# A change to a kernel

A Trainium2 kernel in Tile for eight cores. Each change is traced through the code before it is run; then its result is given, and at the end why.

## The inputs

From the reference program:

~~~python
kernel_name = 'mk_seq_preln_d1_jaxref_r8_60642f'
_drawn_inputs = setup_float32
def setup_float32(seed: int=0):
    np.random.seed(seed)
    _w = jnp.asarray
    def _L0_attn_setup():
        import jax, jax.numpy as jnp
        import numpy as np
        COSINE_SIM_SCALE = 8.0
        LN_EPS = 1e-05
        HEADS = 8
        def _l2norm(t, eps=1e-12):
            return t * jax.lax.rsqrt(jnp.sum(t * t, axis=-1, keepdims=True) + eps)
        key = jax.random.key(0)
        k1, k2, k3 = jax.random.split(key, 3)
        b, n, dim = (2, 256, 128)
        inner = 64
        return {'x': jax.random.normal(k1, (b, n, dim), dtype=jnp.float32), 'ln_w': jnp.ones((dim,), dtype=jnp.float32), 'ln_b': jnp.zeros((dim,), dtype=jnp.float32), 'w_qkv': jax.random.normal(k2, (dim, 3 * inner), dtype=jnp.float32) * 0.02, 'w_out': jax.random.normal(k3, (inner, dim), dtype=jnp.float32) * 0.02}
    _L0_attn_in = _L0_attn_setup()
    def _L0_ffn_setup():
        import jax, jax.numpy as jnp
        import numpy as np
        D, H, O, E, TOPK = (128, 512, 128, 8, 2)
        B, S = (4, 128)
        key = jax.random.key(0)
        ks = jax.random.split(key, 12)
        std = 0.02
        return {'hidden_states': jax.random.normal(ks[0], (B, S, D), dtype=jnp.float32), 'norm_weight': jnp.ones((D,), dtype=jnp.float32), 'router_w': jax.random.normal(ks[1], (E, D), dtype=jnp.float32) * std, 'sw1': jax.random.normal(ks[2], (D, H), dtype=jnp.float32) * (1.0 / np.sqrt(D)), 'sb1': jnp.zeros((H,), dtype=jnp.float32), 'sw2': jax.random.normal(ks[3], (H, O), dtype=jnp.float32) * (1.0 / np.sqrt(H)), 'sb2': jnp.zeros((O,), dtype=jnp.float32), 'ew1': jax.random.normal(ks[4], (E, D, H), dtype=jnp.float32) * (1.0 / np.sqrt(D)), 'eb1': jnp.zeros((E, H), dtype=jnp.float32), 'ew2': jax.random.normal(ks[5], (E, H, O), dtype=jnp.float32) * (1.0 / np.sqrt(H)), 'eb2': jnp.zeros((E, O), dtype=jnp.float32)}
    _L0_ffn_in = _L0_ffn_setup()
    _d = {'L0_attn_x': _L0_attn_in['x'], 'L0_attn_ln_w': _L0_attn_in['ln_w'], 'L0_attn_ln_b': _L0_attn_in['ln_b'], 'L0_attn_w_qkv': _L0_attn_in['w_qkv'], 'L0_attn_w_out': _L0_attn_in['w_out'], 'L0_ffn_norm_weight': _L0_ffn_in['norm_weight'], 'L0_ffn_router_w': _L0_ffn_in['router_w'], 'L0_ffn_sw1': _L0_ffn_in['sw1'], 'L0_ffn_sb1': _L0_ffn_in['sb1'], 'L0_ffn_sw2': _L0_ffn_in['sw2'], 'L0_ffn_sb2': _L0_ffn_in['sb2'], 'L0_ffn_ew1': _L0_ffn_in['ew1'], 'L0_ffn_eb1': _L0_ffn_in['eb1'], 'L0_ffn_ew2': _L0_ffn_in['ew2'], 'L0_ffn_eb2': _L0_ffn_in['eb2']}
    _x0 = _d['L0_attn_x']
    _d['L0_attn_x'] = jax.random.normal(jax.random.fold_in(jax.random.key(0), 1), (32, 256, 128), dtype=_x0.dtype)
    del _x0
    return _d
def setup_float32(seed=0):
    import zlib
    import numpy as np
    out = dict(_drawn_inputs(seed))
    spreads = {'L0_attn_ln_w': (1.0, 0.2),
     'L0_attn_ln_b': (0.0, 0.277),
     'L0_ffn_norm_weight': (1.0, 0.2),
     'L0_ffn_sb1': (0.0, 0.1),
     'L0_ffn_sb2': (0.0, 0.1),
     'L0_ffn_eb1': (0.0, 0.1),
     'L0_ffn_eb2': (0.0, 0.1)}
    factors = {}
    for name, (base, spread) in spreads.items():
        noise = np.random.default_rng([zlib.crc32(name.encode()), seed]).standard_normal(out[name].shape)
        drawn = base * np.exp(spread * noise) if base else spread * noise
        out[name] = jnp.asarray(drawn.astype(out[name].dtype))
    for name, factor in factors.items():
        out[name] = (out[name] * factor).astype(out[name].dtype)
    return out
def setup_inputs():
    return {k: jnp.asarray(v).astype(jnp.bfloat16) for k, v in setup_float32(0).items()}
~~~

## The kernel

This version passes the check below.

~~~python
from concourse import mybir
import concourse.bass as bass
from concourse.masks import make_identity
ACT = mybir.ActivationFunctionType
ALU = mybir.AluOpType
AX = mybir.AxisListType
F32 = mybir.dt.float32
BF = mybir.dt.bfloat16
LIMIT = 1.5
def input_shard_spec():
    return {"L0_attn_x": (("core_a", "core_b", "hbm"), None, None)}
class Buf:
    def __init__(self, make=None, ring=None):
        self.make, self.ring = make, ring
        self.writers, self.readers = [], []
        self.t = None
        self.before = None
class Op:
    __slots__ = ("ready", "opts", "deps", "bufs", "new", "prio", "lat", "start", "end", "eng", "fn", "order", "step", "user")
class Plan:
    def __init__(self):
        self.ops, self.free, self.ring_log, self.dma_free = [], {}, {}, 0.0
        self.slots = {}
    def op(self, opts, prio, r=(), w=(), after=(), lat=0.2, order=(), step=None):
        o = Op()
        o.opts, o.prio, o.lat, o.start, o.ready = opts, prio, lat, None, 0.0
        deps = set(after)
        o.new = []
        for b in r:
            deps.update(b.writers)
        for b in w:
            deps.update(b.readers)
            if not b.writers and b.make is not None:
                o.new.append(b)
        for b in r:
            b.readers.append(o)
        for b in w:
            b.writers.append(o)
        o.deps, o.bufs, o.order, o.step, o.user = deps, list(r) + list(w), list(order), step, (prio if prio >= 1000 else 0)
        self.ops.append(o)
        return o
    def run(self, t0, floor=None):
        todo, self.ops = self.ops, []
        for k in (floor or {}):
            self.free[k] = max(self.free.get(k, t0), floor[k])
        waiting = list(todo)
        order = []
        below = {o: 0.0 for o in todo}
        indeg, succ = {o: 0 for o in todo}, {o: [] for o in todo}
        for o in todo:
            for d in o.deps | set(o.order):
                if d in below:
                    succ[d].append(o)
                    indeg[o] += 1
        ready, topo = [o for o in todo if not indeg[o]], []
        while ready:
            o = ready.pop()
            topo.append(o)
            for n in succ[o]:
                indeg[n] -= 1
                if not indeg[n]:
                    ready.append(n)
        for o in reversed(topo):
            dur = min(d for _, d, _ in o.opts)
            for n in succ[o]:
                below[o] = max(below[o], below[n] + (o.step if o.step is not None and o in n.order else o.lat))
            below[o] += dur
            o.prio = -below[o] + o.user
        while waiting:
            cand = []
            for o in waiting:
                est = t0
                ok = all(d.start is not None for d in o.order)
                if not ok:
                    continue
                for d in o.deps:
                    if d.start is None:
                        ok = False
                        break
                    est = max(est, d.end + d.lat, d.ready)
                if not ok:
                    continue
                for b in o.new:
                    if b.ring is None:
                        continue
                    log = self.ring_log.setdefault(b.ring, [])
                    n = self.slots[b.ring]
                    if len(log) >= n:
                        for u in log[-n].writers + log[-n].readers:
                            if u.start is None:
                                ok = False
                                break
                            est = max(est, u.end + 0.2)
                    if not ok:
                        break
                if not ok:
                    continue
                best = None
                for eng, dur, fn in o.opts:
                    s = max([est] + [self.free.get(e, t0) for e in eng])
                    if best is None or s + dur < best[0] - 1e-9:
                        best = (s + dur, s, eng, dur, fn)
                cand.append((best, o))
            assert cand, "plan is stuck"
            first = min(cand, key=lambda c: (c[0][1], c[1].prio))
            (_, s0, e0, d0, _), _ = first
            pick = first
            for c in cand:
                if set(c[0][2]) & set(e0) and c[1].prio < pick[1].prio and c[0][1] <= s0 + 0.3 * d0:
                    pick = c
            (end, s, eng, dur, fn), o = pick
            o.start, o.end, o.eng, o.fn = s, end, eng, fn
            for e in eng:
                self.free[e] = end
            for b in o.new:
                if b.ring is not None:
                    self.ring_log[b.ring].append(b)
            waiting.remove(o)
            order.append(o)
            for b in o.new:
                b.t = b.make()
            fn()
        return max(o.end for o in order)
def kernel(tc, ins, outs):
    nc = tc.nc
    out = outs[0]
    x_d = ins["L0_attn_x"]
    P, D, H, E, NB = 128, 128, 512, 8, 4
    NE = E + 1
    EPS = 1e-5
    import contextlib
    with contextlib.ExitStack() as st:
        cp = st.enter_context(tc.sbuf_pool(name="const", bufs=1))
        hp = st.enter_context(tc.sbuf_pool(name="hid", bufs=5))
        fb = st.enter_context(tc.sbuf_pool(name="fall", bufs=2))
        dp = st.enter_context(tc.tile_pool(name="dram", bufs=NB, space=bass.MemoryType.DRAM))
        pools = {"s": (st.enter_context(tc.psum_pool(name="ps_s", bufs=2)), 2),
                 "a": (st.enter_context(tc.psum_pool(name="ps_a", bufs=2)), 2),
                 "h": (st.enter_context(tc.psum_pool(name="ps_h", bufs=3)), 3),
                 "y": (st.enter_context(tc.psum_pool(name="ps_y", bufs=1)), 1)}
        pl = Plan()
        for k, (_, n) in pools.items():
            pl.slots[k] = n
        pl.slots["hid"] = 5
        uid = [0]
        def sb(shape, dt, nm):
            uid[0] += 1
            nm = f"{nm}_{uid[0]}"
            return Buf(lambda: cp.tile(shape, dt, name=nm))
        def ps(shape, dt, nm, tag):
            pool = pools[tag][0]
            return Buf(lambda: pool.tile(shape, dt, name=nm, tag=tag), ring=tag)
        def mm(cols, n=1, ghz=1.95):
            return n * max(cols / ghz / 1e3, 0.03)
        x_sb = cp.tile([P, NB, 2, D], BF, name="x_sb")
        rowa = cp.tile([2, D], BF, name="rowa")
        rowb = cp.tile([1 + E, D], BF, name="rowb")
        wqkv = cp.tile([D, 192], BF, name="wqkv")
        w1r = cp.tile([D, NE, H], BF, name="w1r")
        w2 = cp.tile([P, NE, 4, D], BF, name="w2")
        wout = cp.tile([P, D], BF, name="wout")
        b2 = cp.tile([P, D], BF, name="b2")
        ident = cp.tile([P, P], BF, name="ident")
        X = [Buf() for _ in range(NB)]
        LNR, WQ, NWR, W1S, W2S, WO, B2, ID, KON, MASK, SEL = (Buf() for _ in range(11))
        W1R = [Buf() for _ in range(NE)]
        dma_t, hw_t, last_load = [0.0], [0.7], {}
        def load(eng, dst, src, us, w):
            hw_t[0] += 0.37
            start = max(dma_t[0], hw_t[0])
            dma_t[0] = start + us
            e = nc.sync if eng == "S" else nc.scalar
            def go():
                e.dma_start(out=dst, in_=src)
            o = pl.op([(eng, 0.37 if eng == "S" else 0.73, go)], 0, w=w, order=last_load.get(eng, ()))
            last_load[eng] = [o]
            o.ready = start + us + 0.95
            return o
        load("S", x_sb[:, 0, :, :], x_d[0, :, :].rearrange("(t p) d -> p t d", p=P), 0.37, [X[0]])
        load("A", rowa[0:1, :], ins["L0_attn_ln_w"][:].unsqueeze(0), 0.0, [LNR])
        load("A", rowa[1:2, :], ins["L0_attn_ln_b"][:].unsqueeze(0), 0.0, [LNR])
        pl.op([("A", 1.3, lambda: nc.scalar.preload_act_table_set("natural_log_exp_and_others"))], 0)
        load("S", x_sb[:, 1, :, :], x_d[1, :, :].rearrange("(t p) d -> p t d", p=P), 0.37, [X[1]])
        load("S", wqkv[:], ins["L0_attn_w_qkv"][:, :], 0.27, [WQ])
        for b in range(2, NB):
            load("S", x_sb[:, b, :, :], x_d[b, :, :].rearrange("(t p) d -> p t d", p=P), 0.37, [X[b]])
        load("S", rowb[E:E + 1, :], ins["L0_ffn_norm_weight"][:].unsqueeze(0), 0.0, [NWR])
        load("S", w1r[:, 0, :], ins["L0_ffn_sw1"][:, :], 0.37, [W1R[0]])
        load("S", rowb[0:E, :], ins["L0_ffn_router_w"][:, :], 0.0, [NWR])
        for e in range(0, E, 2):
            load("S", w1r[:, 1 + e:3 + e, :], ins["L0_ffn_ew1"][e:e + 2, :, :].rearrange("e d h -> d e h"), 0.8, W1R[1 + e:3 + e])
        ZW = Buf()
        def zero_pads():
            nc.gpsimd.memset(wout[:], 0.0)
            nc.gpsimd.memset(b2[:], 0.0)
        pl.op([("G", 0.35, lambda: make_identity(nc, ident[:]))], 0, w=[ID])
        pl.op([("G", 0.3, zero_pads)], 0, w=[ZW])
        o = load("S", wout[0:64, :], ins["L0_attn_w_out"][:, :], 0.1, [WO])
        o.deps.update(ZW.writers)
        load("S", w2[:, 0, :, :], ins["L0_ffn_sw2"][:, :].rearrange("(c p) o -> p c o", c=4), 0.73, [W2S])
        for e in range(0, E, 4):
            load("S", w2[:, 1 + e:5 + e, :, :].rearrange("p e c o -> p (e c) o"), ins["L0_ffn_ew2"][e:e + 4, :, :].rearrange("e (c p) o -> p (e c) o", c=4), 2.9, [W2S])
        o = load("S", b2[0:E, :], ins["L0_ffn_eb2"][:, :], 0.0, [B2])
        o.deps.update(ZW.writers)
        o = load("S", b2[E:E + 1, :], ins["L0_ffn_sb2"][:].unsqueeze(0), 0.0, [B2])
        o.deps.update(ZW.writers)
        epsc = cp.tile([P, 3], F32, name="epsc")
        id0 = cp.tile([P, 1], F32, name="id0")
        onesf = cp.tile([P, 1], F32, name="onesf")
        maskf = cp.tile([P, P], F32, name="maskf")
        sel = cp.tile([E, E, P], BF, name="sel")
        def consts():
            nc.gpsimd.memset(epsc[:, 0:1], EPS * EPS)
            nc.gpsimd.memset(epsc[:, 1:2], 1e-12)
            nc.gpsimd.memset(epsc[:, 2:3], 1e-8 * EPS)
            nc.gpsimd.memset(onesf[:], 1.0)
            nc.gpsimd.tensor_copy(out=id0[:], in_=ident[:, 0:1])
        pl.op([("G", 0.3, consts)], 0, w=[KON], r=[ID])
        qkp, vaug, combp, onp, p16, m16, vh = [], [], [], [], [], [], []
        for i in range(NB):
            qkp.append(cp.tile([P, 2, 2, 8, 32], BF, name=f"qkp{i}"))
            vaug.append(cp.tile([P, 2, 8, 9], BF, name=f"vaug{i}"))
            combp.append(cp.tile([P, 2, P], BF, name=f"combp{i}"))
            onp.append(cp.tile([P, 2, P], BF, name=f"onp{i}"))
            p16.append(cp.tile([P, 2, 16], F32, name=f"p16{i}"))
            m16.append(cp.tile([P, 2, 8], F32, name=f"m16{i}"))
            vh.append(cp.tile([P, 2, D], BF, name=f"vh{i}"))
        ZQ = [Buf() for _ in range(NB)]
        ZO = [Buf() for _ in range(NB)]
        def zero_q(eng, i):
            eng.memset(qkp[i][:], 0.0)
            eng.memset(qkp[i][:, :, 0, :, 8:9], -1.0)
            eng.memset(qkp[i][:, :, 1, :, 8:9], 1.0)
            eng.memset(vaug[i][:, :, :, 8:9], 1.0)
        def zero_o(i):
            nc.gpsimd.memset(onp[i][:], 0.0)
            nc.gpsimd.memset(p16[i][:], 0.0)
            nc.gpsimd.memset(m16[i][:], 0.0)
            nc.gpsimd.memset(vh[i][:, :, 0:1], 1.0)
            nc.gpsimd.memset(combp[i][:], 0.0)
            nc.gpsimd.memset(combp[i][:, :, E:E + 1], 1.0)
        def mask():
            nc.gpsimd.memset(maskf[:], 0.0)
            nc.gpsimd.affine_select(out=maskf[:], in_=maskf[:], pattern=[[-1, P]], compare_op=ALU.is_ge, fill=-1e30, base=0,
                                    channel_multiplier=1)
        for i in range(NB):
            if i < 3:
                pl.op([("D", 0.65, lambda i=i: zero_q(nc.vector, i))], 1, w=[ZQ[i]])
            else:
                pl.op([("G", 1.1, lambda i=i: zero_q(nc.gpsimd, i))], 1, w=[ZQ[i]])
        for i in range(NB):
            pl.op([("G", 0.75, lambda i=i: zero_o(i))], 22 + 16 * i, w=[ZO[i]])
        pl.op([("G", 0.5, mask)], 3, w=[MASK])
        pl.op([("G", 1.0, lambda: nc.gpsimd.tensor_copy(out=sel[:], in_=ident[0:E, 0:E].unsqueeze(2).to_broadcast([E, E, P])))],
              23, w=[SEL], r=[ID])
        lncol = cp.tile([P, 2], F32, name="lncol")
        nrcol = cp.tile([P, 1 + E], F32, name="nrcol")
        cT = cp.tile([P, P], BF, name="cT")
        cTf = cp.tile([P, P], F32, name="cTf")
        rhl = cp.tile([P, 2, E], BF, name="rhl")
        wor = cp.tile([P, 2, E], BF, name="wor")
        woT = cp.tile([P, P], BF, name="woT")
        w1 = cp.tile([D, NE, 4, P], BF, name="w1")
        LN, NR, CT, CTF, RHL, WOR, WOT = (Buf() for _ in range(7))
        W1, W1Z = [Buf() for _ in range(NE)], [Buf() for _ in range(NE)]
        v = ps([P, 2], BF, "lnps", "a")
        pl.op([("T", 0.1, lambda v=v: nc.tensor.transpose(v.t[:], rowa[:], ident[0:2, 0:2]))], 5, r=[LNR, ID], w=[v])
        pl.op([("D", 0.08, lambda v=v: nc.vector.tensor_copy(out=lncol[:], in_=v.t[:]))], 5, r=[v], w=[LN])
        v = ps([P, 10], BF, "nrps", "h")
        pl.op([("T", 0.1, lambda v=v: nc.tensor.transpose(v.t[:, 0:1 + E], rowb[:], ident[0:1 + E, 0:1 + E]))], 39, r=[NWR, ID], w=[v])
        pl.op([("D", 0.08, lambda v=v: nc.vector.tensor_copy(out=nrcol[:], in_=v.t[:, 0:1 + E]))], 39, r=[v], w=[NR])
        nwc = nrcol[:, E:E + 1]
        pl.op([("D", 0.16, lambda: nc.vector.tensor_scalar(cT[:], ident[:], id0[:], nwc, ALU.subtract, ALU.mult))], 39, r=[NR, KON, ID], w=[CT])
        def split(src, dst):
            nc.vector.tensor_scalar(dst[:, 0, :], src[:], -1.0, None, ALU.mult)
            nc.vector.scalar_tensor_tensor(dst[:, 1, :], src[:], -1.0, dst[:, 0, :], ALU.mult, ALU.subtract)
        def split_pos(src, dst):
            nc.vector.tensor_copy(out=dst[:, 0, :], in_=src[:])
            nc.vector.tensor_tensor(dst[:, 1, :], src[:], dst[:, 0, :], ALU.subtract)
        def router():
            pl.op([("D", 0.2, lambda: nc.vector.tensor_scalar(cTf[:], ident[:], -1.0 / D, nwc, ALU.add, ALU.mult))], 36, r=[NR], w=[CTF])
            v = ps([P, E], F32, "rC_ps", "h")
            pl.op([("T", 0.3, lambda v=v: nc.tensor.matmul(v.t[:], cTf[:], nrcol[:, 0:E], start=True, stop=True))], 36, r=[CTF], w=[v])
            pl.op([("D", 0.4, lambda v=v: split(v.t, rhl))], 36, r=[v], w=[RHL])
            v = ps([P, P], BF, "woT_ps", "h")
            pl.op([("T", 0.1, lambda v=v: nc.tensor.transpose(v.t[:], wout[:], ident[:]))], 36, r=[WO, ID], w=[v])
            pl.op([("D", 0.15, lambda v=v: nc.vector.tensor_copy(out=woT[:], in_=v.t[:]))], 36, r=[v], w=[WOT])
            v = ps([P, E], F32, "wor_ps", "h")
            def wor_mm(v):
                nc.tensor.matmul(v.t[:], woT[:], rhl[:, 0, :], start=True, stop=False)
                nc.tensor.matmul(v.t[:], woT[:], rhl[:, 1, :], start=False, stop=True)
            pl.op([("T", 0.3, lambda v=v: wor_mm(v))], 36, r=[WOT, RHL], w=[v])
            pl.op([("D", 0.4, lambda v=v: split_pos(v.t, wor))], 36, r=[v], w=[WOR])
        def prep(e, prio):
            v = ps([P, H], F32, "w1ps", "h")
            def go():
                nc.tensor.matmul(v.t[:], cT[:], w1r[:, e, :], start=True, stop=True)
            pl.op([("T", 0.45, go)], prio, r=[CT, W1R[e]], w=[v])
            pl.op([("A", 0.48, lambda: nc.scalar.copy(w1[:, e, :, :], v.t[:].rearrange("d (c p) -> d c p", c=4)))],
                  prio, r=[v], w=[W1Z[e]])
        def biases():
            pl.op([("S", 0.37, lambda: nc.sync.dma_start(out=w1[0:1, 0, :, :].rearrange("o c p -> o (c p)"),
                                                        in_=ins["L0_ffn_sb1"][:].unsqueeze(0)))], 41, r=[W1Z[0]], w=[W1[0]], lat=2.1)
            pl.op([("S", 0.37, lambda: nc.sync.dma_start(out=w1[0:1, 1:NE, :, :].rearrange("o e c p -> o (e c p)"),
                                                        in_=ins["L0_ffn_eb1"][:, :].rearrange("e h -> (e h)").unsqueeze(0)))],
                  41, r=W1Z[1:], w=W1[1:], lat=2.1)
        ssa = cp.tile([P, NB, 32], F32, name="ssa")
        rka = cp.tile([P, NB, 32], F32, name="rka")
        every = cp.tile([P, NB + 1, 8, 2 * D], BF, name="every")
        QK = [Buf() for _ in range(NB)]
        VA = [Buf() for _ in range(NB)]
        RK = [Buf() for _ in range(NB)]
        XRT = [sb([P, 256], BF, "xrT") for _ in range(NB)]
        def attn1(b, pr):
            mv, rs1, xn, xT, sq = sb([P, 2, 2], F32, "mv"), sb([P, 2], F32, "rs1"), sb([P, 2, D], BF, "xn"), \
                sb([P, 2, P], BF, "xT"), sb([P, 2, P], F32, "sq")
            st6 = cp.tile([P, 2, 6], F32, name=f"st6_{b}")
            S6 = [Buf(), Buf()]
            for t in range(2):
                pl.op([("D", 0.2, lambda t=t: nc.vector.bn_stats(st6[:, t, :], x_sb[:, b, t, :]))], pr, r=[X[b]], w=[S6[t]], lat=0.13)
            for t in range(2):
                pl.op([("D", 0.08, lambda t=t: nc.vector.bn_aggr(mv.t[:, t, :], st6[:, t, :]))], pr, r=[S6[t]], w=[mv])
            LNV = sb([P, 2], F32, "lnv")
            pl.op([("A", 0.19, lambda: nc.scalar.activation(LNV.t[:], mv.t[:, :, 1], ACT.Ln, bias=epsc[:, 0:1], scale=1.0 + EPS))],
                  pr, r=[mv, KON], w=[LNV])
            pl.op([("A", 0.1, lambda: nc.scalar.activation(rs1.t[:], LNV.t[:], ACT.Exp, scale=-0.5))], pr, r=[LNV], w=[rs1])
            XN = [Buf(), Buf()]
            xn.writers = []
            for t in range(2):
                def go(eng, t=t):
                    eng.tensor_scalar(xn.t[:, t, :], x_sb[:, b, t, :], mv.t[:, t, 0:1], rs1.t[:, t:t + 1], ALU.subtract, ALU.mult)
                pl.op([("D", 0.22, lambda go=go: go(nc.vector)), ("G", 0.76, lambda go=go: go(nc.gpsimd))], pr, r=[rs1], w=[xn])
            tag = "a" if b < 2 else "h"
            xps = ps([P, 2, P], BF, "xT_ps", tag)
            def tr():
                for t in range(2):
                    nc.tensor.transpose(xps.t[:, t, :], xn.t[:, t, :], ident[:])
            pl.op([("T", 0.22, tr)], pr, r=[xn, ID], w=[xps])
            pl.op([("A", 0.45, lambda: nc.scalar.activation(xT.t[:], xps.t[:], ACT.Identity, bias=lncol[:, 1:2], scale=lncol[:, 0:1])),
                   ("D", 0.32, lambda: nc.vector.tensor_scalar(xT.t[:], xps.t[:], lncol[:, 0:1], lncol[:, 1:2], ALU.mult, ALU.add))],
                  pr, r=[xps, LN], w=[xT])
            qps = ps([P, 2, 192], F32, "qkv_ps", tag)
            def proj():
                for t in range(2):
                    nc.tensor.matmul(qps.t[:, t, :], xT.t[:, t, :], wqkv[:], start=True, stop=True)
            pl.op([("T", 0.32, proj)], pr, r=[xT, WQ], w=[qps])
            pl.op([("A", 0.26, lambda: nc.scalar.activation(sq.t[:], qps.t[:, :, 0:128], ACT.Square))], pr, r=[qps], w=[sq])
            pl.op([("D", 0.34, lambda: nc.vector.tensor_reduce(ssa[:, b, :], sq.t[:].rearrange("p t (g d) -> p (t g) d", d=8),
                                                              AX.X, ALU.add))], pr, r=[sq], w=[RK[b]])
            SS = Buf()
            SS.writers = list(RK[b].writers)
            LK = sb([P, 32], F32, "lk")
            pl.op([("A", 0.21, lambda: nc.scalar.activation(LK.t[:], ssa[:, b, :], ACT.Ln, bias=epsc[:, 1:2]))], pr, r=[SS, KON], w=[LK])
            pl.op([("A", 0.12, lambda: nc.scalar.activation(rka[:, b, :], LK.t[:], ACT.Exp, scale=-0.5))], pr, r=[LK], w=[RK[b]])
            pl.op([("A", 0.16, lambda: nc.scalar.copy(vaug[b][:, :, :, 0:8], qps.t[:, :, 128:192].rearrange("p t (h d) -> p t h d", d=8)))],
                  pr + 0.5, r=[qps, ZQ[b]], w=[VA[b]])
            for t in range(2):
                pl.op([("D", 0.2, lambda t=t: nc.vector.tensor_tensor(
                    qkp[b][:, t, :, :, 0:8].rearrange("p q h d -> p (q h) d"),
                    qps.t[:, t, 0:128].rearrange("p (g d) -> p g d", d=8),
                    rka[:, b, t * 16:(t + 1) * 16].unsqueeze(2).to_broadcast([P, 16, 8]), ALU.mult))], pr, r=[qps, RK[b], ZQ[b]], w=[QK[b]])
        def rawx(b, pr):
            v = ps([P, 2, P], BF, "xr_ps", "h")
            def tr():
                for t in range(2):
                    nc.tensor.transpose(v.t[:, t, :], x_sb[:, b, t, :], ident[:])
            pl.op([("T", 0.22, tr)], pr, r=[X[b], ID], w=[v], order=QK[max(b, 1)].writers)
            pl.op([("A", 0.27, lambda: nc.scalar.copy(XRT[b].t[:], v.t[:].rearrange("p t f -> p (t f)"))),
                   ("D", 0.2, lambda: nc.vector.tensor_copy(out=XRT[b].t[:], in_=v.t[:].rearrange("p t f -> p (t f)")))],
                  pr, r=[v], w=[XRT[b]])
        def qk_transposes(b, dst):
            for g in range(2):
                for q in range(2):
                    for t in range(2):
                        nc.tensor.transpose(dst[:, q, g, t * 128:(t + 1) * 128],
                                            qkp[b][:, t, q, g * 4:(g + 1) * 4, :].rearrange("p h d -> p (h d)"), ident[:])
        def row_max(batches):
            for b in batches:
                qT_ps = pools["y"][0].tile([P, 2, 2, 256], BF, name="qTm_ps", tag="y")
                qk_transposes(b, qT_ps)
                qT = fb.tile([P, 2, 2, 256], BF, name="qTm")
                nc.vector.tensor_copy(out=qT[:], in_=qT_ps[:])
                for t in range(2):
                    for r in range(4):
                        sm = pools["y"][0].tile([P, 2, 256], F32, name="sm", tag="y")
                        for g in range(2):
                            nc.tensor.matmul(sm[:, g, 0:128 * (t + 1)], qT[32 * r:32 * r + 32, 0, g, t * 128:(t + 1) * 128],
                                             qT[32 * r:32 * r + 32, 1, g, 0:128 * (t + 1)],
                                             start=True, stop=True, tile_position=(32 * r, 0))
                        sx = fb.tile([P, 2, 256], F32, name="sx")
                        if t:
                            nc.vector.tensor_copy(out=sx[:, :, 0:128], in_=sm[:, :, 0:128])
                        nc.vector.tensor_tensor(sx[:, :, t * 128:(t + 1) * 128], sm[:, :, t * 128:(t + 1) * 128],
                                                maskf[:].unsqueeze(1).to_broadcast([P, 2, 128]), ALU.add)
                        m = fb.tile([P, 2], F32, name="mx")
                        nc.vector.tensor_reduce(m[:], sx[:, :, 0:128 * (t + 1)], AX.X, ALU.max)
                        for g in range(2):
                            nc.vector.tensor_scalar(qkp[b][:, t, 0, 4 * g + r, 8:9], m[:, g:g + 1], -1.0, -1.0, ALU.mult, ALU.add)
        def check(batches, pr):
            n, b0 = len(batches), batches[0]
            okc, ok1 = cp.tile([P, n], F32, name=f"okc{b0}"), cp.tile([P, n], F32, name=f"ok1{b0}")
            flag = cp.tile([1, 1], mybir.dt.int32, name=f"flag{b0}")
            OK, OK1, FL = Buf(), Buf(), Buf()
            def either(dur, go):
                return [("D", dur, lambda: go(nc.vector)), ("G", dur + 0.11, lambda: go(nc.gpsimd))]
            for i, b in enumerate(batches):
                n2, n3 = sb([P, 32], F32, "n2"), sb([P, 32], F32, "n3")
                pl.op(either(0.1, lambda e, b=b, n2=n2: e.tensor_tensor(n2.t[:], ssa[:, b, :], rka[:, b, :], ALU.mult)), pr, r=[RK[b]], w=[n2])
                pl.op(either(0.1, lambda e, b=b, n2=n2, n3=n3: e.tensor_tensor(n3.t[:], n2.t[:], rka[:, b, :], ALU.mult)),
                      pr, r=[RK[b], n2], w=[n3])
                pl.op([("D", 0.1, lambda i=i, n3=n3: nc.vector.tensor_reduce(okc[:, i:i + 1], n3.t[:], AX.X, ALU.max))], pr, r=[n3], w=[OK], lat=0.13)
            pl.op([("D", 0.07, lambda: nc.vector.tensor_scalar(ok1[:], okc[:], LIMIT, None, ALU.is_le))], pr, r=[OK], w=[OK1])
            v = ps([1, 1], F32, "cnt_ps", "h")
            def count():
                for i in range(n):
                    nc.tensor.matmul(v.t[:], ok1[:, i:i + 1], onesf[:], start=(i == 0), stop=(i == n - 1))
            pl.op([("T", 0.06 * n, count)], pr, r=[OK1, KON], w=[v])
            pl.op([("D", 0.08, lambda: nc.vector.tensor_copy(out=flag[:], in_=v.t[:]))], pr, r=[v], w=[FL], lat=0.1)
            def branch():
                ok = nc.values_load(flag[0:1, 0:1], engines=[mybir.EngineType.PE, mybir.EngineType.DVE], min_val=0, max_val=n * P)
                with tc.If(ok < n * P):
                    row_max(batches)
            pl.op([("TD", 1.1, branch)], pr, r=[FL, MASK, ID] + [QK[b] for b in batches], w=[SAFE[b] for b in batches])
        SAFE = [Buf() for _ in range(NB)]
        S = [dict() for _ in range(NB)]
        def attn2(b, pr):
            s = S[b]
            qps = ps([P, 2, 2, 256], BF, "qT_ps", "a")
            qT = sb([P, 2, 2, 256], BF, "qT")
            pl.op([("T", 0.6, lambda: qk_transposes(b, qps.t))], pr, r=[QK[b], SAFE[b], ID], w=[qps])
            for q in range(2):
                pl.op([("D", 0.33, lambda q=q: nc.vector.tensor_copy(out=qT.t[:, q, :, :], in_=qps.t[:, q, :, :])),
                       ("A", 0.48, lambda q=q: nc.scalar.copy(qT.t[:, q, :, :], qps.t[:, q, :, :]))], pr, r=[qps], w=[qT])
            pT0 = cp.tile([P, 4, 2, 256], BF, name=f"pT0_{b}")
            pT1 = cp.tile([P, 4, 2, 128], BF, name=f"pT1_{b}")
            P0, P1 = [Buf(), Buf()], [Buf(), Buf()]
            M0, M1 = [Buf(), Buf()], [Buf(), Buf()]
            for r in range(4):
                v = ps([P, 2, 256], F32, "s0", "s")
                def sc(r=r, v=v):
                    for g in range(2):
                        nc.tensor.matmul(v.t[:, g, :], qT.t[32 * r:32 * r + 32, 1, g, 0:128], qT.t[32 * r:32 * r + 32, 0, g, :],
                                         start=True, stop=True, tile_position=(32 * r, 0))
                pl.op([("T", 0.35, sc)], pr, r=[qT], w=[v])
                pl.op([("A", 0.48, lambda r=r, v=v: nc.scalar.activation(pT0[:, r, :, :], v.t[:], ACT.Exp, scale=8.0))], pr, r=[v], w=[P0[r // 2]])
                if r % 2:
                    def am(r=r):
                        nc.gpsimd.affine_select(out=pT0[:, r - 1:r + 1, :, 0:128], in_=pT0[:, r - 1:r + 1, :, 0:128],
                                                pattern=[[0, 4], [1, 128]], compare_op=ALU.is_ge, fill=0.0, base=0, channel_multiplier=-1)
                    pl.op([("G", 0.58, am)], pr, r=[P0[r // 2]], w=[M0[r // 2]])
            for r in range(4):
                v = ps([P, 2, 128], F32, "s1", "s")
                def sc1(r=r, v=v):
                    for g in range(2):
                        nc.tensor.matmul(v.t[:, g, :], qT.t[32 * r:32 * r + 32, 1, g, 128:256], qT.t[32 * r:32 * r + 32, 0, g, 128:256],
                                         start=True, stop=True, tile_position=(32 * r, 0))
                pl.op([("T", 0.25, sc1)], pr, r=[qT], w=[v])
                pl.op([("A", 0.26, lambda r=r, v=v: nc.scalar.activation(pT1[:, r, :, :], v.t[:], ACT.Exp, scale=8.0))], pr, r=[v], w=[P1[r // 2]])
                if r % 2:
                    def am1(r=r):
                        nc.gpsimd.affine_select(out=pT1[:, r - 1:r + 1, :, :], in_=pT1[:, r - 1:r + 1, :, :], pattern=[[0, 4], [1, 128]],
                                                compare_op=ALU.is_ge, fill=0.0, base=0, channel_multiplier=-1)
                    pl.op([("G", 0.58, am1)], pr, r=[P1[r // 2]], w=[M1[r // 2]])
            ops_ = ps([P, 2, 8, 9], F32, "o_ps", "a")
            def av():
                for r in range(4):
                    for g in range(2):
                        h = g * 4 + r
                        nc.tensor.matmul(ops_.t[:, 0, h, :], pT0[:, r, g, 0:128], vaug[b][:, 0, h, :], start=True, stop=True)
                        nc.tensor.matmul(ops_.t[:, 1, h, :], pT0[:, r, g, 128:256], vaug[b][:, 0, h, :], start=True, stop=False)
                        nc.tensor.matmul(ops_.t[:, 1, h, :], pT1[:, r, g, :], vaug[b][:, 1, h, :], start=False, stop=True)
            pl.op([("T", 0.75, av)], pr, r=M0 + M1 + [VA[b]], w=[ops_])
            rec = sb([P, 2, 8], F32, "rec")
            ON, oT = Buf(), sb([P, 2, P], BF, "oT")
            pl.op([("D", 0.17, lambda: nc.vector.reciprocal(rec.t[:], ops_.t[:, :, :, 8]))], pr, r=[ops_], w=[rec])
            pl.op([("D", 0.2, lambda: nc.vector.tensor_tensor(
                onp[b][:, :, 0:64].rearrange("p t (h d) -> p t h d", d=8), ops_.t[:, :, :, 0:8],
                rec.t[:].unsqueeze(3).to_broadcast([P, 2, 8, 8]), ALU.mult))], pr, r=[ops_, rec, ZO[b]], w=[ON])
            tps = ps([P, 2, P], BF, "oT_ps", "a")
            def tr():
                for t in range(2):
                    nc.tensor.transpose(tps.t[:, t, :], onp[b][:, t, :], ident[:])
            pl.op([("T", 0.2, tr)], pr, r=[ON, ID], w=[tps])
            pl.op([("D", 0.2, lambda: nc.vector.tensor_copy(out=oT.t[:], in_=tps.t[:])),
                   ("A", 0.27, lambda: nc.scalar.copy(oT.t[:], tps.t[:]))], pr, r=[tps], w=[oT])
            prj = ps([P, 2, D], F32, "pr", "a")
            def proj():
                for t in range(2):
                    nc.tensor.matmul(prj.t[:, t, :], oT.t[:, t, :], wout[:], start=True, stop=True)
            pl.op([("T", 0.2, proj)], pr, r=[oT, WO], w=[prj])
            x1 = sb([P, 2, D], F32, "x1")
            s["x1"] = x1
            pl.op([("D", 0.34, lambda: nc.vector.tensor_tensor(x1.t[:], prj.t[:], x_sb[:, b, :, :], ALU.add))], pr, r=[prj, X[b]], w=[x1])
            lg = ps([P, 2, E], F32, "lg", "a")
            def logits():
                for t in range(2):
                    xr, ot = XRT[b].t[:, t * 128:(t + 1) * 128], oT.t[:, t, :]
                    nc.tensor.matmul(lg.t[:, t, :], xr, rhl[:, 0, :], start=True, stop=False)
                    nc.tensor.matmul(lg.t[:, t, :], xr, rhl[:, 1, :], start=False, stop=False)
                    nc.tensor.matmul(lg.t[:, t, :], ot, wor[:, 0, :], start=False, stop=False)
                    nc.tensor.matmul(lg.t[:, t, :], ot, wor[:, 1, :], start=False, stop=True)
            pl.op([("T", 0.3, logits)], pr + 0.5, r=[oT, XRT[b], RHL, WOR], w=[lg])
            st6, mv = cp.tile([P, 2, 6], F32, name=f"st6b_{b}"), sb([P, 2, 2], F32, "mvb")
            S6 = [Buf(), Buf()]
            for t in range(2):
                pl.op([("D", 0.2, lambda t=t: nc.vector.bn_stats(st6[:, t, :], x1.t[:, t, :]))], pr, r=[x1], w=[S6[t]], lat=0.13)
            for t in range(2):
                pl.op([("D", 0.08, lambda t=t: nc.vector.bn_aggr(mv.t[:, t, :], st6[:, t, :]))], pr, r=[S6[t]], w=[mv])
            ln2, rs2 = sb([P, 2], F32, "ln2"), sb([P, 2], F32, "rs2")
            pl.op([("A", 0.19, lambda: nc.scalar.activation(ln2.t[:], mv.t[:, :, 1], ACT.Ln, bias=epsc[:, 2:3], scale=1.0 + 1e-8))],
                  pr, r=[mv, KON], w=[ln2], lat=0.13)
            pl.op([("A", 0.1, lambda: nc.scalar.activation(rs2.t[:], ln2.t[:], ACT.Exp, scale=-0.5))], pr, r=[ln2], w=[rs2])
            VH = Buf()
            for t in range(2):
                pl.op([("D", 0.26, lambda t=t: nc.vector.tensor_scalar(vh[b][:, t, 1:D], x1.t[:, t, 1:D], mv.t[:, t, 0:1], rs2.t[:, t:t + 1],
                                                                      ALU.subtract, ALU.mult))], pr, r=[x1, mv, rs2, ZO[b]], w=[VH])
            vT = sb([P, 256], BF, "vT")
            s["vT"] = vT
            vps = ps([P, 2, P], BF, "vT_ps", "a")
            def trv():
                for t in range(2):
                    nc.tensor.transpose(vps.t[:, t, :], vh[b][:, t, :], ident[:])
            pl.op([("T", 0.2, trv)], pr, r=[VH, ID], w=[vps])
            pl.op([("D", 0.2, lambda: nc.vector.tensor_copy(out=vT.t[:], in_=vps.t[:].rearrange("p t f -> p (t f)"))),
                   ("A", 0.27, lambda: nc.scalar.copy(vT.t[:], vps.t[:].rearrange("p t f -> p (t f)")))], pr, r=[vps], w=[vT])
            ex, ex1, p = sb([P, 2, E], F32, "ex"), sb([P, 2, E], F32, "ex1"), p16[b]
            for t in range(2):
                pl.op([("A", 0.08, lambda t=t: nc.scalar.activation(ex.t[:, t, :], lg.t[:, t, :], ACT.Exp, scale=rs2.t[:, t:t + 1]))],
                      pr, r=[lg, rs2], w=[ex])
            PV, top, M2, rest, den, den1, se, CB = Buf(), sb([P, 2, 8], F32, "top"), Buf(), sb([P, 2, 16], F32, "rest"), \
                sb([P, 2], F32, "den"), sb([P, 2], F32, "den1"), sb([P, 2, E], F32, "se"), Buf()
            pl.op([("D", 0.08, lambda: nc.vector.tensor_scalar(ex1.t[:], ex.t[:], 1.0, None, ALU.add))], pr, r=[ex], w=[ex1], lat=0.13)
            pl.op([("D", 0.17, lambda: nc.vector.reciprocal(p[:, :, 0:E], ex1.t[:]))], pr, r=[ex1, ZO[b]], w=[PV], lat=0.13)
            for t in range(2):
                pl.op([("D", 0.08, lambda t=t: nc.vector.max(top.t[:, t, :], p[:, t, 0:E]))], pr, r=[PV], w=[top], lat=0.13)
            pl.op([("D", 0.07, lambda: nc.vector.tensor_copy(out=m16[b][:, :, 0:2], in_=top.t[:, :, 0:2]))], pr, r=[top], w=[M2], lat=0.13)
            pl.op([("D", 0.07, lambda: nc.vector.scalar_tensor_tensor(den.t[:], top.t[:, :, 0], 1e-6, top.t[:, :, 1], ALU.add, ALU.add))],
                  pr, r=[top], w=[den], lat=0.13)
            for t in range(2):
                pl.op([("D", 0.09, lambda t=t: nc.vector.match_replace(rest.t[:, t, :], m16[b][:, t, :], p[:, t, :], 0.0))],
                      pr, r=[M2, PV], w=[rest], lat=0.13)
            pl.op([("D", 0.08, lambda: nc.vector.reciprocal(den1.t[:], den.t[:]))], pr, r=[den], w=[den1], lat=0.13)
            pl.op([("D", 0.09, lambda: nc.vector.tensor_tensor(se.t[:], p[:, :, 0:E], rest.t[:, :, 0:E], ALU.subtract))],
                  pr, r=[rest, PV], w=[se], lat=0.13)
            pl.op([("D", 0.09, lambda: nc.vector.tensor_tensor(combp[b][:, :, 0:E], se.t[:], den1.t[:].unsqueeze(2).to_broadcast([P, 2, E]),
                                                              ALU.mult))], pr, r=[se, den1, ZO[b]], w=[CB])
            cps = ps([P, 2, P], BF, "cT_ps", "a")
            def trc():
                for t in range(2):
                    nc.tensor.transpose(cps.t[:, t, :], combp[b][:, t, :], ident[:])
            pl.op([("T", 0.2, trc)], pr, r=[CB, ID], w=[cps])
            combT = sb([P, 256], BF, "combT")
            s["combT"] = combT
            pl.op([("D", 0.2, lambda: nc.vector.tensor_copy(out=combT.t[:], in_=cps.t[:].rearrange("p t f -> p (t f)"))),
                   ("A", 0.27, lambda: nc.scalar.copy(combT.t[:], cps.t[:].rearrange("p t f -> p (t f)")))], pr, r=[cps], w=[combT])
            xe = cp.tile([P, E, 256], BF, name=f"xe_{b}")
            XE = [Buf() for _ in range(E // 2)]
            s["xe"], s["XE"] = xe, XE
            if b == 0:
                for i in range(E // 2):
                    v = ps([P, 2, 256], F32, "cb_ps", "h")
                    def bc(i=i, v=v):
                        for k in range(2):
                            nc.tensor.matmul(v.t[:, k, :], sel[:, 2 * i + k, :], combT.t[0:E, :], start=True, stop=True)
                    pl.op([("T", 0.3, bc)], pr, r=[combT, SEL], w=[v])
                    pl.op([("D", 0.6, lambda i=i, v=v: nc.vector.tensor_tensor(
                        xe[:, 2 * i:2 * i + 2, :], v.t[:], vT.t[:].unsqueeze(1).to_broadcast([P, 2, 256]), ALU.mult))], pr, r=[v, vT], w=[XE[i]])
                return
            CD, CBT = Buf(lambda: dp.tile([E, 256], BF, name="cd")), sb([P, E, 256], BF, "cB")
            pl.op([("S", 0.4, lambda: nc.sync.dma_start(out=CD.t[:, :], in_=combT.t[0:E, :]))], pr, r=[combT], w=[CD], lat=2.0)
            pl.op([("S", 0.4, lambda: nc.sync.dma_start(out=CBT.t[:].rearrange("p e f -> p (e f)"),
                                                        in_=CD.t[:, :].rearrange("e f -> (e f)").partition_broadcast(P)))],
                  pr, r=[CD], w=[CBT], lat=3.6)
            for i in range(E // 2):
                def mul(eng, i=i):
                    eng.tensor_tensor(xe[:, 2 * i:2 * i + 2, :], CBT.t[:, 2 * i:2 * i + 2, :],
                                      vT.t[:].unsqueeze(1).to_broadcast([P, 2, 256]), ALU.mult)
                pl.op([("D", 0.35, lambda mul=mul: mul(nc.vector)), ("G", 1.12, lambda mul=mul: mul(nc.gpsimd))], pr, r=[CBT, vT], w=[XE[i]])
        chain = []
        def ffn(b, t0, nt, slot, pr):
            s = S[b]
            ntok = nt * 128
            per = 512 // ntok
            lo = t0 * 128
            y = ps([P, nt, D], F32, "y", "y")
            steps = [(e, c) for e in range(NE) for c in range(0, 4, per)]
            pend = []
            firstop = []
            def layer2(n, h):
                e, c = steps[n]
                def go():
                    for k in range(per):
                        for t in range(nt):
                            nc.tensor.matmul(y.t[:, t, :], h.t[:, k, t * 128:(t + 1) * 128], w2[:, e, c + k, :],
                                             start=(n == 0 and k == 0 and t == 0), stop=False, skip_group_check=True)
                o = pl.op([("T", mm(128, 4), go)], pr + 0.1 + 0.01 * n, r=[h, W2S], w=[y], after=firstop)
                if not firstop:
                    firstop.append(o)
            for n, (e, c) in enumerate(steps):
                hps = ps([P, per, ntok], F32, "hps", "h")
                h = Buf(lambda: hp.tile([P, per, ntok], BF, name="h", tag="h"), ring="hid")
                def l1(e=e, c=c, hps=hps):
                    rhs = s["vT"].t[:, lo:lo + ntok] if e == 0 else s["xe"][:, e - 1, lo:lo + ntok]
                    for k in range(per):
                        nc.tensor.matmul(hps.t[:, k, :], w1[:, e, c + k, :], rhs, start=True, stop=True)
                src = s["vT"] if e == 0 else s["XE"][(e - 1) // 2]
                chain[:] = [pl.op([("T", mm(512), l1)], pr + 0.01 * n, r=[src, W1[e]], w=[hps], order=chain, step=0.26)]
                pl.op([("A", 0.48, lambda h=h, hps=hps: nc.scalar.activation(h.t[:], hps.t[:], ACT.Relu)),
                       ("D", 0.6, lambda h=h, hps=hps: nc.vector.tensor_scalar(h.t[:], hps.t[:], 0.0, None, ALU.max))],
                      pr + 0.01 * n, r=[hps], w=[h])
                pend.append((n, h))
                if len(pend) > 2:
                    layer2(*pend.pop(0))
            for q in pend:
                layer2(*q)
            def bias():
                for t in range(nt):
                    nc.tensor.matmul(y.t[:, t, :], s["combT"].t[:, lo + t * 128:lo + (t + 1) * 128], b2[:], start=False, stop=True,
                                     skip_group_check=True)
            pl.op([("T", mm(128, nt), bias)], pr + 0.3, r=[s["combT"], B2], w=[y], after=list(y.writers))
            mine = sb([P, nt, D], BF, "mine")
            pl.op([("D", 0.07 + 0.135 * nt, lambda: nc.vector.tensor_tensor(mine.t[:], y.t[:], s["x1"].t[:, t0:t0 + nt, :], ALU.add))],
                  pr - 50, r=[y, s["x1"]], w=[mine])
            GOT = Buf()
            dst = every[:, slot, :, 0:nt * D]
            pl.op([("G", 0.2, lambda: box["cc"].remote_dma_broadcast_einops(
                dst, mine.t[:].rearrange("p t d -> p (t d)"), remote_sem=box["cc"].sems[slot], repeat="R p f -> S p R f"))],
                pr - 50, r=[mine], w=[GOT], lat=4.0)
            pl.op([("G", 0.05, lambda: box["cc"].wait_inc(box["cc"].sems[slot], 16, acquire=[dst]))], 1000 + slot, r=[GOT], w=[GOT],
                  after=GOT.writers)
            for t in range(nt):
                def store(t=t):
                    nc.sync.dma_start(out=out[:, :, :].rearrange("(r b) (t p) d -> b t p r d", b=NB, p=P)[b, t0 + t, :, :, :],
                                      in_=every[:, slot, :, t * D:(t + 1) * D])
                pl.op([("S", 0.4, store)], 1000, r=[GOT])
        box = {}
        for b in range(NB):
            attn1(b, 10 if b == 0 else 30 + b)
        for b in range(NB):
            rawx(b, 37 + 0.1 * b)
        check([0], 12)
        check([1, 2, 3], 35)
        router()
        for e in range(NE):
            prep(e, 40 + 0.1 * e)
        biases()
        for b in range(NB):
            attn2(b, 20 if b == 0 else 100 + 10 * b)
        for b in range(NB - 1):
            ffn(b, 0, 2, b, 200 + 10 * b)
        ffn(NB - 1, 0, 1, NB - 1, 230)
        ffn(NB - 1, 1, 1, NB, 240)
        with tc.collective(replica_groups=[list(range(8))], shared_outs=[every[:]], sems=NB + 1) as cc:
            box["cc"] = cc
            with tc.manual_schedule():
                t = pl.run(0.0)
        print("plan", t)
~~~

## The check

Each version is built for the chip and then run in the instruction-level simulator with its race detector on. The run must end, and the outputs must be finite and agree with the reference within bounds. A version can fail by a data race, a semaphore race, a deadlock, NaN or inf, wrong values, a read of memory that it has not written, or a refusal by the build. The simulator fills memory that was never written with NaN and refuses most reads of bytes that still belong to an earlier tile. Tile gives a tile its slot at its first write; tiles of one tag take their slots in the order in which the code first writes them, while other ready work may be reordered; a deadlock over slots is found when the kernel is built.

## Change 1, to the kernel above

~~~diff
--- before.py
+++ after.py
@@ -7,6 +7,7 @@
 F32 = mybir.dt.float32
 BF = mybir.dt.bfloat16
 LIMIT = 1.5
+FILL = 0.85
 def input_shard_spec():
     return {"L0_attn_x": (("core_a", "core_b", "hbm"), None, None)}
 class Buf:
@@ -16,16 +17,16 @@
         self.t = None
         self.before = None
 class Op:
-    __slots__ = ("ready", "opts", "deps", "bufs", "new", "prio", "lat", "start", "end", "eng", "fn", "order", "step", "user")
+    __slots__ = ("ready", "opts", "deps", "bufs", "new", "prio", "lat", "start", "end", "eng", "fn", "order", "cold", "step", "user")
 class Plan:
     def __init__(self):
         self.ops, self.free, self.ring_log, self.dma_free = [], {}, {}, 0.0
-        self.slots = {}
+        self.slots, self.idle = {}, None
     def op(self, opts, prio, r=(), w=(), after=(), lat=0.2, order=(), step=None):
         o = Op()
         o.opts, o.prio, o.lat, o.start, o.ready = opts, prio, lat, None, 0.0
         deps = set(after)
-        o.new = []
+        o.new, o.cold = [], False
         for b in r:
             deps.update(b.writers)
         for b in w:
@@ -109,6 +110,15 @@
                 if set(c[0][2]) & set(e0) and c[1].prio < pick[1].prio and c[0][1] <= s0 + 0.3 * d0:
                     pick = c
             (end, s, eng, dur, fn), o = pick
+            if "T" in eng and self.idle is not None and not o.cold:
+                t, n = self.free.get("T", t0), 0
+                while t + self.idle[0] <= s - 0.1 and n < 12:
+                    t += self.idle[0]
+                    n += 1
+                for _ in range(int(n * FILL + 0.5)):
+                    self.idle[1]()
+            elif o.cold:
+                self.idle = None
             o.start, o.end, o.eng, o.fn = s, end, eng, fn
             for e in eng:
                 self.free[e] = end
@@ -418,6 +428,7 @@
             pl.op([("D", 0.08, lambda: nc.vector.tensor_copy(out=flag[:], in_=v.t[:]))], pr, r=[v], w=[FL], lat=0.1)
             def branch():
                 ok = nc.values_load(flag[0:1, 0:1], engines=[mybir.EngineType.PE, mybir.EngineType.DVE], min_val=0, max_val=n * P)
+                scratch.clear()
                 with tc.If(ok < n * P):
                     row_max(batches)
             pl.op([("TD", 1.1, branch)], pr, r=[FL, MASK, ID] + [QK[b] for b in batches], w=[SAFE[b] for b in batches])
@@ -594,6 +605,7 @@
                             nc.tensor.matmul(y.t[:, t, :], h.t[:, k, t * 128:(t + 1) * 128], w2[:, e, c + k, :],
                                              start=(n == 0 and k == 0 and t == 0), stop=False, skip_group_check=True)
                 o = pl.op([("T", mm(128, 4), go)], pr + 0.1 + 0.01 * n, r=[h, W2S], w=[y], after=firstop)
+                o.cold = True
                 if not firstop:
                     firstop.append(o)
             for n, (e, c) in enumerate(steps):
@@ -633,7 +645,7 @@
                     nc.sync.dma_start(out=out[:, :, :].rearrange("(r b) (t p) d -> b t p r d", b=NB, p=P)[b, t0 + t, :, :, :],
                                       in_=every[:, slot, :, t * D:(t + 1) * D])
                 pl.op([("S", 0.4, store)], 1000, r=[GOT])
-        box = {}
+        box, scratch = {}, []
         for b in range(NB):
             attn1(b, 10 if b == 0 else 30 + b)
         for b in range(NB):
@@ -650,6 +662,16 @@
             ffn(b, 0, 2, b, 200 + 10 * b)
         ffn(NB - 1, 0, 1, NB - 1, 230)
         ffn(NB - 1, 1, 1, NB, 240)
+        warm = cp.tile([P, H], BF, name="warm")
+        warmed = []
+        def keep_warm():
+            if not scratch:
+                if not warmed:
+                    nc.vector.memset(warm[:], 0.0)
+                    warmed.append(1)
+                scratch.append(pools["y"][0].tile([P, H], F32, name="scratch", tag="y"))
+            nc.tensor.matmul(scratch[0][:], warm[:, 0:P], warm[:], start=True, stop=True)
+        pl.idle = (0.27, keep_warm)
         with tc.collective(replica_groups=[list(range(8))], shared_outs=[every[:]], sems=NB + 1) as cc:
             box["cc"] = cc
             with tc.manual_schedule():
~~~

### Trace

1. Hunks in order.
 - `FILL = 0.85`: a constant.
 - `Op.__slots__` gains `cold`, `Plan.__init__` gains `self.idle = None`, and `op` sets `o.cold = False`.
 - `Plan.run`: after the pick and before `b.make()` and `fn()`, a gap on "T" calls `self.idle[1]()` up to `int(12 * 0.85 + 0.5)` = 10 times. A cold op sets `self.idle = None`.
 - `branch()`: `scratch.clear()` between `values_load` and `tc.If`.
 - `layer2`: `o.cold = True`.
 - `box, scratch = {}, []`.
 - New SBUF tile `warm` [128, 512] BF. `keep_warm` writes it once by `nc.vector.memset`, takes a tile `scratch` [128, 512] F32 from pool `ps_y` under tag "y" (one buffer), and issues one matmul into it. `pl.idle = (0.27, keep_warm)`.

2. Python names. `branch` runs inside `pl.run`, after `scratch` is bound in `kernel`, so the closure cell is filled. In `run`, the new block assigns `t` and `n`. `n` is reassigned before its other use (`n = self.slots[b.ring]`), and `t` has no other use there. `eng` is a string such as "T" or "TD", so `"T" in eng` holds for both. `cold` is in `__slots__`. This closes.

3. Does the filler change the plan? The block reads `self.free.get("T", t0)` into a local `t` and never writes `self.free`. Starts, ends, engines and pick order are therefore those of the old plan. All original instructions come out in the same order, with extra ones between them. In particular, both branches keep their place relative to the first `y` tile.

4. Operand legality. `nc.tensor.matmul(scratch[0][:], warm[:, 0:P], warm[:], start=True, stop=True)` has K = 128, M = 128 and N = 512. The output is 512 fp32 columns = 2048 bytes, exactly one bank, and the Trainium skill's PSUM page allows one bank per matmul. Operands are bf16 in SBUF and the output is fp32 in PSUM. The `memset` is bf16 into SBUF on VectorE. Legal.

5. Who writes `warm` before the first read? First trip: `scratch` is empty and `warmed` is empty, so the memset covers all 128 x 512 elements and is emitted ahead of the first matmul. The tile dependency makes TensorE wait for VectorE. Middle trip: `scratch` holds a tile, so only the matmul is issued. After a clear, `warmed` holds 1 and no second memset is needed. Can the memset land inside an `If` that is skipped? `keep_warm` is called only from `run`, before `fn()`, so it is always outside the conditional body. Values are 0, so the product is 0 and no NaN arises.

6. Could the TensorE wait on the memset close a cycle? The memset sits in emission order after VectorE ops that are already emitted. Each of those depends only on ops emitted before it, because a candidate requires `d.start` for every dependency. The wait points backwards. No cycle.

7. Slots of tag "y", in emission order. The old sequence is: `qTm_ps` and eight `sm` tiles in If [0]; the same three times in If [1,2,3]; then five `y` tiles from `ffn`. The new one puts `scratch` A before If [0] (if a gap exists), B between the Ifs, and C after the second.
 - Is A written again after `qTm_ps` takes the slot? The last fill before the branch comes before `fn()`. Then `scratch.clear()` runs before `with tc.If`, so the next `keep_warm` after the branch asks for a new tile. A has no later accessor.
 - Is B written inside or past the second If? The same clear drops it.
 - Is C written after the first `y`? The first op that makes `y` is the first `layer2`, whose `r=[h, W2S], w=[y]` is marked `cold`. For it, `not o.cold` is false, so no fill is issued and `elif o.cold: self.idle = None` runs before `b.make()`. Nothing sets `idle` again. C's last matmul precedes `y`.
 Each tile's life ends before the next starts, so one buffer suffices.

8. `o.cold = True` is set on every `layer2` return, while `bias` is not marked. Can `bias` meet a live `idle`? It has `after=list(y.writers)`, so all the `layer2` ops of its group come first. Closed.

9. Crossing the conditional. `scratch` A is live outside and its successor is written inside the If body. TensorE writes both, and the Trainium skill's TensorE page says matmuls start and complete in program order. If the body is skipped, nothing there needs the slot. Going outwards, the write of B must follow VectorE's read of the last `sm`. That is the dependence the first `y` already has on the second If's `sm`, tracked through the same one-buffer pool. How the builder places the release of an outer tile around an If is not in the printed lines; this is a residual uncertainty, not a fault.

10. Bank collisions. The filler touches only the bank of pool `ps_y`. VectorE touches that bank only through `sm` and `qTm_ps` in the branch and through `y` at the end of a group. All are separated from `scratch` by slot turnover, and nobody reads `scratch`. The pools total 2+2+3+1 = 8 banks, unchanged. The row-tile warning: `sm` matmuls at `tile_position=(32*r, 0)` share the bank, but `scratch` B waits for the VectorE read of the last `sm`, which follows its matmuls. On entry, the first TensorE instructions in the body are full-array transposes. No overlap.

11. Written-bits. `scratch` matmuls with `start=True` clear and then set the bits over all 512 columns and four quadrants. The first `layer2` has `start=(n == 0 and k == 0 and t == 0)`: true for the first matmul, which clears the whole bank, so t = 1 finds clear bits and overwrites. Would a filler between two `layer2` ops wipe the sums? `idle` is already None by then. The groups in "s", "a" and "h" lie in other banks, and fills are issued only between ops, never within `av`, `logits` or `wor_mm`. Sums are unaffected.

12. SBUF space. `warm` adds 1024 bytes per partition. The large items are `w1r`, `w2`, `w1` at 9216 each, `every` 20480, `qkp` 8192, about 74 KiB for the four `attn2` sets, about 9 KiB for `attn1`, and about 13 KiB for `hid` and `fall`. With the rest this comes to roughly 172 KiB, against about 208 KiB usable. Far from the limit.

13. Semaphores and the collective. No `wait_inc`, remote DMA or `sems` index changes. Each core builds the same filler. Added TensorE instructions shift counts that the framework generates itself.

14. Weighing. No certain fault remains. The riskiest new access is the `scratch` matmul sharing the one "y" buffer with the branch tiles and `y`. It is closed by `scratch.clear()` before `tc.If` and by `elif o.cold: self.idle = None` ahead of `b.make()`. The remaining doubt is the outer tile's release across the conditional, which would show as a build deadlock. The forecast is a pass.

Verdict before the run: it passes the check (chance of passing: 83 in 100).

### Result

The version passed the check.

## Why change 1 passed

A near version deadlocked:

~~~text
concourse.bass_interp.DeadlockException: Deadlock detected!
Tile qTm_ps_435 (needed by I-434, BassTileConditionalBlock from kernel.py::431) is waiting for a slot of tag 'y' of pool 'ps_y' (bufs=1); all of that tag's slots are held by scratch_251.
If the tiles on a line above must be live at the same time, raise bufs= for their tag or give some of them another tag.
Core 0, ins I-529, InstTensorReduce from kernel.py::358 deadlocked waiting for instruction I-434, BassTileConditionalBlock from kernel.py::431 to start in instruction I-529
[cut]
~~~

From that version to this one:

~~~diff
--- before.py
+++ after.py
@@ -429,4 +429,5 @@
             def branch():
                 ok = nc.values_load(flag[0:1, 0:1], engines=[mybir.EngineType.PE, mybir.EngineType.DVE], min_val=0, max_val=n * P)
+                scratch.clear()
                 with tc.If(ok < n * P):
                     row_max(batches)
@@ -645,5 +646,5 @@
                                       in_=every[:, slot, :, t * D:(t + 1) * D])
                 pl.op([("S", 0.4, store)], 1000, r=[GOT])
-        box = {}
+        box, scratch = {}, []
         for b in range(NB):
             attn1(b, 10 if b == 0 else 30 + b)
@@ -663,8 +664,10 @@
         ffn(NB - 1, 1, 1, NB, 240)
         warm = cp.tile([P, H], BF, name="warm")
-        scratch = []
+        warmed = []
         def keep_warm():
             if not scratch:
-                nc.vector.memset(warm[:], 0.0)
+                if not warmed:
+                    nc.vector.memset(warm[:], 0.0)
+                    warmed.append(1)
                 scratch.append(pools["y"][0].tile([P, H], F32, name="scratch", tag="y"))
             nc.tensor.matmul(scratch[0][:], warm[:, 0:P], warm[:], start=True, stop=True)
~~~

The riskiest place is the single buffer of tag "y" in `ps_y`, now shared by the filler's `scratch`, the branch's `qTm_ps` and `sm`, and the FFN's `y`. Its slot is freed only after a tile's last accessor. `scratch.clear()` stands in `branch()` after `values_load` and before `with tc.If`, so the next `keep_warm` takes a new tile. The old tile therefore has no accessor after the block, and `qTm_ps` can take the slot. Towards the FFN, the first `layer2` is `cold`. It gets no filler, and `self.idle = None` runs before `b.make()`, so the last `scratch` is finished before `y` needs the slot.

The near version lacked the clear. One `scratch` served fillers on both sides of the conditional. Its later matmuls stood behind the block in TensorE's order, while the block needed the slot that they kept alive. The message names this pair: `qTm_ps_435`, needed by I-434, a `BassTileConditionalBlock`, waits for a slot of tag 'y' held by `scratch_251`. Whether the arm would be taken at run time does not matter, because the cycle is found at build. The deciding rule comes from the message: a tile waits until a slot of its tag is free. The code supplies the lifetimes.

On a chip. No chip run of this version is shown, and a pass in the simulator leaves that open.

The trace in hindsight. The forecast was right. Step 7 decided it, following `scratch` across the clear and up to the first `layer2`. One number is off: step 12's "about 74 KiB for the four `attn2` sets" recounts to 74,368 bytes per partition, 72.6 KiB, with each tile padded to a multiple of 32 bytes. Its total of roughly 172 KiB stands.

Step 7's order, both Ifs and "then five `y` tiles", rests on a plan order that is not printed: the first FFN does not depend on `check([1, 2, 3], 35)`. If that branch came later, `idle` would already be None, so the filler argument holds either way. Step 9 left open how an outer tile is released around an If. The pass settles that for this build, and the near message shows the deadlock that step 14 named as the remaining doubt. Step 9's "If the body is skipped, nothing there needs the slot" is false for the builder: the message shows the conditional block itself waiting for the slot of `qTm_ps`, whichever way the condition would go.

To carry over. When filler work borrows a one-buffer tag also used inside a conditional block, check that no filler after the block still writes the tile allocated before it, and that the filler stops before the tag's next long-lived tile.
